# A change to a kernel

A Trainium2 kernel in raw Bass for eight cores. Each change is traced through the code before it is run; then its result is given, and at the end why.

## The inputs

From the reference program:

~~~python
kernel_name = 'mk_seq_postln_d1_jaxref_1024_9dcb24'
def setup_inputs(seed: int = 0):
    np.random.seed(seed)
    _w = jnp.asarray
    def _L0_attn_setup():
        import jax, jax.numpy as jnp
        import numpy as np
        B, S, D = (4, 2048, 1024)
        key = jax.random.key(seed)
        k1, k2 = jax.random.split(key)
        x = jax.random.normal(k1, (B, S, D), dtype=jnp.float32)
        W = jax.random.normal(k2, (2 * D, D), dtype=jnp.float32) * 0.02
        return {'x': x, 'W': W}
    _L0_attn_in = _L0_attn_setup()
    def _L0_ffn_setup():
        import jax, jax.numpy as jnp
        import numpy as np
        DIM = 1024
        def _reference_tuple_inner(x, W_r, W_k, W_v, mu_r, mu_k):
            B, T, C = x.shape
            x_prev = jnp.concatenate([jnp.zeros((B, 1, C), x.dtype), x[:, :-1, :]], axis=1)
            xr = mu_r * x + (1.0 - mu_r) * x_prev
            xk = mu_k * x + (1.0 - mu_k) * x_prev
            r = jax.nn.sigmoid(jnp.einsum('btc,dc->btd', xr, W_r))
            k = jnp.einsum('btc,dc->btd', xk, W_k)
            k_act = jnp.square(jax.nn.relu(k))
            out = r * jnp.einsum('btc,dc->btd', k_act, W_v)
            new_state = x[:, -1, :]
            return (out, new_state)
        key = jax.random.key(seed)
        ks = jax.random.split(key, 6)
        B, T, C = (8, 2048, DIM)
        x = jax.random.normal(ks[0], (B, T, C), dtype=jnp.float32)
        s = 1.0 / np.sqrt(C)
        W_r = jax.random.uniform(ks[1], (C, C), jnp.float32, -s, s)
        W_k = jax.random.uniform(ks[2], (C, C), jnp.float32, -s, s)
        W_v = jax.random.uniform(ks[3], (C, C), jnp.float32, -s, s)
        mu_r = jax.random.uniform(ks[4], (C,), jnp.float32)
        mu_k = jax.random.uniform(ks[5], (C,), jnp.float32)
        return {'x': x, 'W_r': W_r, 'W_k': W_k, 'W_v': W_v, 'mu_r': mu_r, 'mu_k': mu_k}
    _L0_ffn_in = _L0_ffn_setup()
    _d = {
        "L0_attn_x": _L0_attn_in["x"],
        "L0_attn_W": _L0_attn_in["W"],
        "L0_ffn_W_r": _L0_ffn_in["W_r"],
        "L0_ffn_W_k": _L0_ffn_in["W_k"],
        "L0_ffn_W_v": _L0_ffn_in["W_v"],
        "L0_ffn_mu_r": _L0_ffn_in["mu_r"],
        "L0_ffn_mu_k": _L0_ffn_in["mu_k"],
    }
    _x0 = _d["L0_attn_x"]
    _d["L0_attn_x"] = jax.random.normal(jax.random.fold_in(jax.random.key(seed), 1), (8, 2048, 1024), dtype=_x0.dtype)
    del _x0
    return _d
~~~

## The kernel

This version passes the check below. Lines that stand in the diff are not repeated here, as marked.

~~~python
import contextlib
import numpy as np
import concourse.bass as bass
import concourse.mybir as mybir
from concourse.bass_utils import run_bass_kernel_spmd
F32 = mybir.dt.float32
BF16 = mybir.dt.bfloat16
AF = mybir.ActivationFunctionType
ALU = mybir.AluOpType
AX = mybir.AxisListType
S, D = 2048, 1024
NCH = D // 128
NQ = S // 128
EPS = 1e-5
BASE = 16_416
KB = 1024
NST = 6
def build_program():
    nc = bass.Bass("TRN2", target_bir_lowering=False)
    def din(name, shape):
        return nc.dram_tensor(name, shape, F32, kind="ExternalInput").ap()
    x0_d = din("x0", [D, S])
    xtok_d = din("xtok", [S, D])
    wk_d, wv_d = din("wk", [D, D]), din("wv", [D, D])
    fr_d, fk_d, fv_d = din("fr", [D, D]), din("fk", [D, D]), din("fv", [D, D])
    mur_d, muk_d = din("mur", [128, NCH]), din("muk", [128, NCH])
    ident_d, mask_d = din("identm", [128, 128]), din("maskadd", [128, 128])
    y_d = nc.dram_tensor("y", [S, D], F32, kind="ExternalOutput").ap()
    x1_d = nc.dram_tensor("x1", [S, D], F32, kind="Internal").ap()
    x1t_d = nc.dram_tensor("x1t", [D, S], F32, kind="Internal").ap()
    def at(name, shape, dt, off):
        return nc.alloc_sbuf_tensor_at(name, shape, dt, offset=BASE + off, align_bytes=4).ap()
    def hilo(name, n, w, off):
        hi = at(name + "H", [128, n * w], BF16, off).rearrange("p (c w) -> p c w", w=w)
        lo = at(name + "L", [128, n * w], BF16, off + 2 * n * w).rearrange("p (c w) -> p c w", w=w)
        return hi, lo
    oA, oB, oC, oD, oE = 0, 32 * KB, 64 * KB, 96 * KB, 128 * KB
# ... lines 38 to 44 stand in the diff
    WK, WV = hilo("WK", 8, 1024, oD), hilo("WV", 8, 1024, oE)
    XP = [hilo("XP0", 8, 512, oF), hilo("XP1", 8, 512, oG), hilo("XP2", 8, 512, oF), hilo("XP3", 8, 512, oG)]
    XQ = [hilo("XQ0", 8, 512, oE + 16 * KB), hilo("XQ1", 8, 512, oG),
          hilo("XQ2", 8, 512, oE + 16 * KB), XP[3]]
    STG = [at(f"STG{i}", [128, 512], F32, oST + i * 2 * KB) for i in range(NST)]
# ... lines 50 to 62 stand in the diff
    IDN = at("IDN", [128, 128], F32, oM)
    MASK = at("MASK", [128, 128], F32, oM + 512)
    MUR = at("MUR", [128, NCH], F32, oM + 1024)
    MUK = at("MUK", [128, NCH], F32, oM + 1056)
    NEGM = at("NEGM", [128, 1], F32, oM + 1088)
    MX4 = at("MX4", [128, 4], F32, oM + 1104)
    Z4 = at("Z4", [128, 4], F32, oM + 1120)
    ZC = at("ZC", [128, 1], F32, oM + 1136)
    RZ = [at(f"RZ{i}", [128, 1], F32, oM + 1140 + 4 * i) for i in range(2)]
    BN = at("BN", [128, 12], F32, oM + 1152)
    MV = [at(f"MV{i}", [128, 2], F32, oM + 1200 + 8 * i) for i in range(2)]
    VE = [at(f"VE{i}", [128, 1], F32, oM + 1216 + 4 * i) for i in range(2)]
    RS = [at(f"RS{i}", [128, 1], F32, oM + 1224 + 4 * i) for i in range(2)]
    NEGH = at("NEGH", [128, 1], F32, oM + 1232)
    CONST0 = nc.alloc_sbuf_tensor_at("CONST0", [128, 1], F32, offset=BASE + oM + 1236, align_bytes=4)
    nc.const_aps.register(F32, 0.0, CONST0.ap())
    PS = [nc.alloc_psum_tensor(f"ps{i}", [128, 512], F32).ap() for i in range(8)]
    stack = contextlib.ExitStack()
    def sem(name):
        return stack.enter_context(nc.semaphore(name))
    ld_c = sem("ld_c")
    ld_st = [sem(f"ld_st{i}") for i in range(NST)]
    ld_z, st_x1, st_xt = ([sem(f"{n}{i}") for i in range(2)] for n in ("ld_z", "st_x1", "st_xt"))
    ld_xt = sem("ld_xt")
    ld_x1, st_y = ([sem(f"{n}{i}") for i in range(3)] for n in ("ld_x1", "st_y"))
    pe_p, pe_s, pe_t, pe_pv, pe_f = sem("pe_p"), sem("pe_s"), sem("pe_t"), sem("pe_pv"), sem("pe_f")
    v_step, v_st, v_p, v_pt = sem("v_step"), sem("v_st"), sem("v_p"), sem("v_pt")
    v_negm, v_z, v_var, v_x1 = sem("v_negm"), sem("v_z"), sem("v_var"), sem("v_x1")
    v_mx, v_mix, v_sq, v_ka = sem("v_mx"), sem("v_mix"), sem("v_sq"), sem("v_ka")
# ... lines 92 to 98 stand in the diff
        def ws(d, h, cc, w):
# ... lines 100 to 109 stand in the diff
            return xs((n - 32) // 8, cc, XP[(n - 32) // 8])
# ... lines 111 to 118 stand in the diff
    def G(q):
        return q // 4 + 1
    def first(q):
        return sum(G(p) for p in range(q + 1, NQ))
    def wid(q, g):
        return min(512, (q + 1) * 128 - g * 512)
    def t_p(q, g):
        return first(q) + 2 * max(0, NQ - 2 - q) + g
    def t_x(q, i):
        return (t_p(q - 1, 0) + G(q - 1) if q > 0 else 70) + i
# ... lines 129 to 137 stand in the diff
                sy.wait_ge(v_st, n - NST + 1)
            sy.dma_start(out=STG[n % NST], in_=chunk(n)[0]).then_inc(ld_st[n % NST], 16)
        for n in range(4):
            load(n)
        sy.dma_start(out=IDN, in_=ident_d).then_inc(ld_c, 16)
# ... lines 143 to 179 stand in the diff
            if n + 3 < 16:
                load_x1(n + 3)
        for i in range(3):
            sy.wait_ge(st_y[i], 16 * ((16 - i + 2) // 3))
    def gpsimd_program(gp):
        def load_z(q):
            gp.dma_start(out=Z[q % 2], in_=xtok_d[q * 128:(q + 1) * 128, :]).then_inc(ld_z[q % 2], 16)
# ... lines 187 to 192 stand in the diff
        load_z(14)
# ... lines 194 to 199 stand in the diff
                gp.wait_ge(a_xt, 2 * m + i + 1)
                dst = x1t_d[i * 512:(i + 1) * 512, q * 128:(q + 1) * 128].rearrange("(c p) s -> p c s", p=128)
                gp.dma_start(out=dst, in_=XTS[i].rearrange("p (c s) -> p c s", s=128)).then_inc(st_xt[i], 16)
# ... lines 203 to 226 stand in the diff
                        c = slice((4 * h + j) * 128, (4 * h + j + 1) * 128)
                        a = (WK[0][:, cc, c], WK[1][:, cc, c])
                        b = (x[0][:, cc, :], x[1][:, cc, :])
                    else:
                        a = tuple(y[:, cc, j * 128:(j + 1) * 128] for y in x)
                        b = tuple(y[:, cc, h * 512:(h + 1) * 512] for y in WV)
                    mm = triple(PS[(ss % 2) * 4 + j], a, b, cc == 0, cc == NCH - 1)
                    if cc == NCH - 1:
                        mm.then_inc(pe_p, 1)
        def scores(q):
            if q in (11, 7, 3):
                te.wait_ge(v_st, 72 + 8 * (2 - q // 4))
            x = XQ[q // 4]
            c = slice((q % 4) * 128, (q % 4 + 1) * 128)
            for g in range(G(q)):
                w = wid(q, g)
                if q < 15:
                    te.wait_ge(a_exp, first(q + 1) + g + 1)
                elif g < 3:
                    te.wait_ge(v_p, 60)
                else:
                    te.wait_ge(v_p, 64)
                for dc in range(NCH):
                    mm = triple(PS[g][:, 0:w], (x[0][:, dc, c], x[1][:, dc, c]),
                                (K[g][0][:, dc, 0:w], K[g][1][:, dc, 0:w]), dc == 0, dc == NCH - 1)
                mm.then_inc(pe_s, 1)
        def bank_free(e):
            if e < 2:
                te.wait_ge(v_p, 64)
            elif t_kind[e - 2][0] == "p":
                te.wait_ge(v_pt, t_kind[e - 2][1] + 1)
            else:
                te.wait_ge(a_xt, t_kind[e - 2][1] + 1)
        def flip_p(q, g):
            e = t_p(q, g)
            te.wait_ge(a_exp, first(q) + g + 1)
            bank_free(e)
            for j in range(wid(q, g) // 128):
                c = g * 512 + j * 128
                mm = te.transpose(PS[4 + e % 2][:, j * 128:(j + 1) * 128], PROB[:, c:c + 128], IDN)
            mm.then_inc(pe_t, 1)
        def flip_x(q, i):
            e = t_x(q, i)
            te.wait_ge(v_x1, NQ - q)
            bank_free(e)
            for j in range(4):
# ... lines 273 to 278 stand in the diff
            n = G(q)
            flip_p(q, 0)
            if n > 1:
# ... lines 282 to 287 stand in the diff
                if g == n - 1 and q < 15:
                    flip_x(q + 1, 0)
                if g == 0 and q < 15:
                    te.wait_ge(v_z, 15 - q)
                te.wait_ge(v_pt, first(q) + g + 1)
                pt = PT[(first(q) + g) % 2]
                nj = wid(q, g) // 128
                for j in range(nj):
                    ph, pl = pt[:, j * 128:(j + 1) * 128], pt[:, 512 + j * 128:512 + (j + 1) * 128]
                    vh, vl = V[g][0], V[g][1]
                    beg, end = g == 0 and j == 0, g == n - 1 and j == nj - 1
                    te.matmul(PS[6], ph, vh[:, j, 0:512], start=beg, stop=False)
                    te.matmul(PS[7], ph, vh[:, j, 512:1024], start=beg, stop=False)
                    te.matmul(PS[6], ph, vl[:, j, 0:512], start=False, stop=False)
                    te.matmul(PS[7], ph, vl[:, j, 512:1024], start=False, stop=False)
                    te.matmul(PS[6], pl, vh[:, j, 0:512], start=False, stop=end)
                    mm = te.matmul(PS[7], pl, vh[:, j, 512:1024], start=False, stop=end)
                    if j == nj - 1:
# ... lines 306 to 348 stand in the diff
        done = [0]
        def step(ins):
            ins.then_inc(v_step, 1)
            done[0] += 1
            ve.wait_ge(v_step, done[0])
        def minus(out, high, full):
            return ve.scalar_tensor_tensor(out, high, -1.0, full, op0=ALU.mult, op1=ALU.add)
        def low_st(a, b):
            for n in range(a, b):
                _, hi, lo = chunk(n)
                ve.wait_ge(a_st, n + 1)
                minus(lo, hi, STG[n % NST]).then_inc(v_st, 1)
        def low_p(ss):
            kind, h, tt = proj(ss)
            for j in range(4):
                ve.wait_ge(a_p, 4 * ss + j + 1)
                ps = PS[(ss % 2) * 4 + j]
                if kind == "K":
                    minus(K[tt][1][:, 4 * h + j, :], K[tt][0][:, 4 * h + j, :], ps).then_inc(v_p, 1)
                else:
                    c = slice(h * 512, (h + 1) * 512)
# ... lines 370 to 380 stand in the diff
        low_st(48, 56)
        for ss in range(4, 8):
            low_p(ss)
        low_st(56, 64)
        for ss in range(8, 16):
            low_p(ss)
        def row_max(q, g):
            w = wid(q, g)
            ve.wait_ge(pe_s, first(q) + g + 1)
            if g == G(q) - 1:
                d = PS[g][:, w - 128:w]
                step(ve.tensor_tensor(d, d, MASK, op=ALU.add))
            step(ve.reduce_max(MX4[:, g:g + 1], PS[g][:, 0:w], axis=AX.X))
        def neg_max(q):
            ve.reduce_max(NEGM, MX4[:, 0:G(q)], axis=AX.X, negate=True).then_inc(v_negm, 1)
        def low_p_t(q, g):
            k, w = first(q) + g, wid(q, g)
            ve.wait_ge(a_pt, k + 1)
            minus(PT[k % 2][:, 512:512 + w], PT[k % 2][:, 0:w],
                  PS[4 + t_p(q, g) % 2][:, 0:w]).then_inc(v_pt, 1)
        def inv_sum(q):
            ve.wait_ge(a_exp, first(q) + G(q))
            step(ve.reduce_sum(ZC, Z4[:, 0:G(q)], axis=AX.X))
            step(ve.tensor_scalar_mul(ZC, ZC, 2.0))
            step(ve.reciprocal(RZ[q % 2], ZC))
        def variance(m, src, eps):
            for h in range(2):
                st = ve.bn_stats(BN[:, 6 * h:6 * h + 6], src[:, h * 512:(h + 1) * 512])
            step(st)
            step(ve.bn_aggr(MV[m % 2], BN))
            ve.tensor_scalar_add(VE[m % 2], MV[m % 2][:, 1:2], eps).then_inc(v_var, 1)
        def normal(m, buf):
            ve.wait_ge(g_rs, m + 1)
            return ve.tensor_scalar(buf, buf, MV[m % 2][:, 0:1], RS[m % 2],
                                    op0=ALU.subtract, op1=ALU.mult)
        def attn_rows(q):
            ve.wait_ge(ld_z[q % 2], 16 * ((15 - q) // 2 + 1))
            ve.wait_ge(pe_pv, first(q) + G(q))
            z = Z[q % 2]
            ve.scalar_tensor_tensor(z[:, 0:512], PS[6], RZ[q % 2], z[:, 0:512],
                                    op0=ALU.mult, op1=ALU.add)
            ve.scalar_tensor_tensor(z[:, 512:1024], PS[7], RZ[q % 2], z[:, 512:1024],
                                    op0=ALU.mult, op1=ALU.add).then_inc(v_z, 1)
            ve.wait_ge(v_z, 16 - q)
# ... lines 425 to 442 stand in the diff
        neg_max(15)
        for q in range(15, -1, -1):
            low_p_t(q, 0)
            if G(q) > 1:
                low_p_t(q, 1)
            inv_sum(q)
            if q < 15:
                attn_rows(q + 1)
            if q > 0:
                row_max(q - 1, 0)
            if q < 15:
                normal(14 - q, Z[(q + 1) % 2]).then_inc(v_x1, 1)
            for g in range(1, G(q - 1) if q > 0 else 0):
                row_max(q - 1, g)
            if q > 0:
# ... lines 458 to 500 stand in the diff
                c = slice(h * 512, (h + 1) * 512)
# ... lines 502 to 508 stand in the diff
                step(ve.tensor_tensor(x1[:, c], x1[:, c], r, op=ALU.add))
                if h == 1:
                    variance(16 + n, x1, EPS)
# ... lines 512 to 522 stand in the diff
            for n in range(a, b):
                sc.wait_ge(ld_st[n % NST], 16 * (n // NST + 1))
                sc.copy(chunk(n)[1], STG[n % NST]).then_inc(a_st, 1)
        def high_p(ss):
            kind, h, tt = proj(ss)
            for j in range(4):
                sc.wait_ge(pe_p, 4 * ss + j + 1)
                ps = PS[(ss % 2) * 4 + j]
                if kind == "K":
# ... lines 532 to 542 stand in the diff
        high_st(48, 56)
        for ss in range(4, 8):
            high_p(ss)
        high_st(56, 64)
        for ss in range(8, 16):
            high_p(ss)
        def expo(q, g):
            w = wid(q, g)
            if g == 0:
                sc.wait_ge(v_negm, 16 - q)
            if q < 15:
                sc.wait_ge(pe_t, t_p(q + 1, g) + 1)
            sc.activation(out=PROB[:, g * 512:g * 512 + w], in_=PS[g][:, 0:w], func=AF.Exp,
                          bias=NEGM, scale=1.0, accum_out=Z4[:, g:g + 1]).then_inc(a_exp, 1)
        def high_p_t(q, g):
            k, w = first(q) + g, wid(q, g)
            sc.wait_ge(pe_t, t_p(q, g) + 1)
            if k >= 2:
                sc.wait_ge(pe_pv, k - 1)
            sc.copy(PT[k % 2][:, 0:w], PS[4 + t_p(q, g) % 2][:, 0:w]).then_inc(a_pt, 1)
        def rows_t(q):
            for i in range(2):
                sc.wait_ge(pe_t, t_x(q, i) + 1)
                if q < 15:
                    sc.wait_ge(st_xt[i], 16 * (15 - q))
                sc.copy(XTS[i], PS[4 + t_x(q, i) % 2]).then_inc(a_xt, 1)
# ... lines 569 to 575 stand in the diff
        for q in range(15, -1, -1):
            high_p_t(q, 0)
            if G(q) > 1:
                high_p_t(q, 1)
            for g in range(2):
                if q > 0 and g < G(q - 1):
                    expo(q - 1, g)
            for g in range(2, G(q)):
# ... lines 584 to 635 stand in the diff
        blk.tensor(tensor_program)
        blk.vector(vector_program)
        blk.scalar(scalar_program)
    stack.close()
    return nc
_NC_CACHE = []
def kernel(L0_attn_x, L0_attn_W, L0_ffn_W_r, L0_ffn_W_k, L0_ffn_W_v, L0_ffn_mu_r, L0_ffn_mu_k):
    x = np.asarray(L0_attn_x, dtype=np.float32)
    wat = np.asarray(L0_attn_W, np.float32)
    def flip(w):
        return np.ascontiguousarray(np.asarray(w, np.float32).T)
    def cols(m):
        return np.ascontiguousarray(np.asarray(m, np.float32).reshape(NCH, 128).T)
    mask = np.where(np.arange(128)[None, :] <= np.arange(128)[:, None], np.float32(0.0), np.float32(-1e30))
    if not _NC_CACHE:
        _NC_CACHE.append(build_program())
    nc = _NC_CACHE[0]
    shared = {"wk": flip(wat[:D]), "wv": flip(wat[D:]), "fr": flip(L0_ffn_W_r), "fk": flip(L0_ffn_W_k),
              "fv": flip(L0_ffn_W_v), "mur": cols(L0_ffn_mu_r), "muk": cols(L0_ffn_mu_k),
              "identm": np.eye(128, dtype=np.float32), "maskadd": mask.astype(np.float32)}
    in_maps = [dict(shared, x0=flip(x[b]), xtok=np.ascontiguousarray(x[b])) for b in range(8)]
    res = run_bass_kernel_spmd(nc, in_maps, core_ids=list(range(8)))
    return np.stack([np.asarray(r["y"]) for r in res.results], axis=0).astype(np.float32)
~~~

## The check

Each version is built for the chip and then run in the instruction-level simulator with its race detector on. The run must end, and the outputs must be finite and agree with the reference within bounds. A version can fail by a data race, a semaphore race, a deadlock, NaN or inf, wrong values, a read of memory that it has not written, or a refusal by the build. The simulator fills memory that was never written with NaN and refuses most reads of bytes that still belong to an earlier tile.

## Change 1, to the kernel above

~~~diff
--- before.py
+++ after.py
@@ -38,7 +38,8 @@
     oF = 160 * KB
     oG = oF + 16 * KB + 32
     oST = oG + 16 * KB
-    oM = oST + NST * 2 * KB
+    oX = oST + NST * 2 * KB
+    oM = oX + 2 * KB
     K = [hilo("K0", 8, 512, oA), hilo("K1", 8, 512, oB), hilo("K2", 8, 512, oC), hilo("K3", 8, 512, oE)]
     V = [hilo("V0", 4, 1024, oA + 16 * KB), hilo("V1", 4, 1024, oB + 16 * KB),
          hilo("V2", 4, 1024, oC + 16 * KB), hilo("V3", 4, 1024, oF)]
@@ -50,13 +51,13 @@
     PROB = at("PROB", [128, 2048], F32, oD)
     PT = [at(f"PT{i}", [128, 1024], BF16, oD + 8 * KB + i * 2 * KB) for i in range(2)]
     Z = [at(f"Z{i}", [128, 1024], F32, oD + 12 * KB + i * 4 * KB) for i in range(2)]
-    XTS = [at(f"XTS{i}", [128, 512], F32, oD + 20 * KB + i * 2 * KB) for i in range(2)]
-    MA = [at(f"MA{i}", [128, 512], F32, oD + 24 * KB + i * 2 * KB) for i in range(3)]
-    FR, FK, FV = hilo("FR", 8, 1024, oC), hilo("FK", 8, 1024, oB), hilo("FV", 8, 1024, oA)
-    XR, XK = hilo("XR", 8, 512, oE), hilo("XK", 8, 512, oG)
+    XTS = [at(f"XTS{i}", [128, 512], F32, oD + 24 * KB + i * 2 * KB) for i in range(2)]
+    MA = [at(f"MA{i}", [128, 512], F32, o) for i, o in enumerate((oD + 20 * KB, oD + 22 * KB, oX))]
+    FK, FR, FV = hilo("FK", 8, 1024, oC), hilo("FR", 8, 1024, oB), hilo("FV", 8, 1024, oA)
+    XK, XR = hilo("XK", 8, 512, oE), hilo("XR", 8, 512, oE + 16 * KB)
     X1T = at("X1T", [128, 8 * 513], F32, oF).rearrange("p (c w) -> p c w", w=513)
-    KA = hilo("KA", 8, 512, oD)
-    R = at("R", [128, 4 * 1024], F32, oE + 16 * KB).rearrange("p (c w) -> p c w", w=1024)
+    KA = hilo("KA", 8, 512, oG)
+    R = at("R", [128, 4 * 1024], F32, oD).rearrange("p (c w) -> p c w", w=1024)
     X1 = [at(f"X1_{i}", [128, 1024], F32, oD + 16 * KB + i * 4 * KB) for i in range(3)]
     KT = [at(f"KT{i}", [128, 512], F32, oD + 28 * KB + i * 2 * KB) for i in range(2)]
     MB = [at(f"MB{i}", [128, 512], F32, oST + i * 2 * KB) for i in range(3)]
@@ -92,7 +93,7 @@
     v_v, v_y, v_init = sem("v_v"), sem("v_y"), sem("v_init")
     a_st, a_p, a_pt, a_exp = sem("a_st"), sem("a_p"), sem("a_pt"), sem("a_exp")
     a_xt, a_mh, a_r, a_k, a_kh = sem("a_xt"), sem("a_mh"), sem("a_r"), sem("a_k"), sem("a_kh")
-    g_rs = sem("g_rs")
+    g_rs, g_d, g_zero = sem("g_rs"), sem("g_d"), sem("g_zero")
     def chunk(n):
         def xs(tt, cc, x):
             return x0_d[cc * 128:(cc + 1) * 128, tt * 512:(tt + 1) * 512], x[0][:, cc, :], x[1][:, cc, :]
@@ -100,10 +101,8 @@
             c = slice(h * 512, (h + 1) * 512)
             return d[cc * 128:(cc + 1) * 128, c], w[0][:, cc, c], w[1][:, cc, c]
         cc = n % 8
-        if n < 16:
-            return xs(0, n // 2, XP[0]) if n % 2 == 0 else ws(wk_d, 0, n // 2, WK)
         if n < 24:
-            return ws(wk_d, 1, cc, WK)
+            return xs(0, n // 3, XP[0]) if n % 3 == 0 else ws(wk_d, n % 3 - 1, n // 3, WK)
         if n < 40:
             return ws(wv_d, (n - 24) // 8, cc, WV)
         if n < 64:
@@ -111,8 +110,12 @@
         if n < 88:
             return xs(10 - n // 8, cc, XQ[10 - n // 8])
         w = (n - 88) // 16
-        return ws((fr_d, fk_d, fv_d)[w], (n - 88) // 8 % 2, cc, (FR, FK, FV)[w])
-    N_WR, N_WK, N_WV = 88, 104, 120
+        return ws((fk_d, fr_d, fv_d)[w], (n - 88) // 8 % 2, cc, (FK, FR, FV)[w])
+    N_WK, N_WR, N_WV, N_ALL = 88, 104, 120, 136
+    CASTS = {15: (64, 68), 14: (68, 72), 12: (72, 76), 11: (76, 80), 8: (80, 84), 7: (84, 88),
+             6: (88, 92), 5: (92, 96), 4: (96, 100), 3: (100, 104), 2: (104, 108), 1: (108, 112)}
+    MIXES = {9: (0, 3), 8: (3, 6), 7: (6, 8), 1: (8, 10), 0: (10, 13)}
+    TILES = {3: (0, 1), 2: (1, 2), 1: (2, 4), 0: (4, 6)}
     def proj(ss):
         tt, j = ss // 4, ss % 4
         return ("V" if (j >= 2) != (tt == 3) else "K"), j % 2, tt
@@ -129,9 +132,13 @@
     t_kind = {t_p(q, g): ("p", first(q) + g) for q in range(NQ) for g in range(G(q))}
     t_kind.update({t_x(q, i): ("x", 2 * (NQ - 1 - q) + i) for q in range(NQ) for i in range(2)})
     def mix_dst(n):
-        return (XR if n // 8 % 2 == 0 else XK), n % 8, (MUR if n // 8 % 2 == 0 else MUK)
+        return (XK if n // 8 % 2 == 0 else XR), n % 8, (MUK if n // 8 % 2 == 0 else MUR)
     def mtmp(n):
-        return MA if n < 16 else MB
+        return (MA if n < 24 else MB)[n % 3]
+    def bank(g):
+        return 1 + g % 3 if g < 8 else (3, 0, 6, 7, 1, 2, 4, 5)[g % 8]
+    def gate_tile(j):
+        return j % 4, j // 4
     def sync_program(sy):
         def load(n):
             if n >= NST:
@@ -143,37 +150,41 @@
         sy.dma_start(out=MASK, in_=mask_d).then_inc(ld_c, 16)
         sy.dma_start(out=MUR, in_=mur_d).then_inc(ld_c, 16)
         sy.dma_start(out=MUK, in_=muk_d).then_inc(ld_c, 16)
-        for n in range(4, 80):
+        for n in range(4, 86):
             load(n)
         def load_x1t(i):
             tt = 3 - i
             src = x1t_d.rearrange("(c p) s -> p c s", p=128)
+            for h in range(2):
+                sy.wait_ge(st_xt[h], 16 * min(16, 17 - 4 * tt))
             if tt > 0:
                 sy.dma_start(out=X1T, in_=src[:, :, tt * 512 - 1:(tt + 1) * 512]).then_inc(ld_xt, 16)
             else:
                 sy.dma_start(out=X1T[:, :, 1:513], in_=src[:, :, 0:512]).then_inc(ld_xt, 16)
         sy.wait_ge(pe_pv, first(12) + 4)
-        sy.wait_ge(st_xt[0], 16 * 5)
-        sy.wait_ge(st_xt[1], 16 * 5)
         load_x1t(0)
-        for n in range(80, 136):
+        for n in range(86, N_WV):
+            load(n)
+        sy.wait_ge(v_mix, 16)
+        load_x1t(1)
+        for n in range(N_WV, N_ALL):
             load(n)
         def load_x1(n):
             if n >= 3:
                 sy.wait_ge(st_y[n % 3], 16 * (n // 3))
             t = (3 - n // 4) * 4 + n % 4
             sy.dma_start(out=X1[n % 3], in_=x1_d[t * 128:(t + 1) * 128, :]).then_inc(ld_x1[n % 3], 16)
-        sy.wait_ge(v_mix, 16)
+        sy.wait_ge(v_mix, 24)
         for i in range(2):
             sy.wait_ge(st_x1[i], 16 * 8)
             sy.wait_ge(st_xt[i], 16 * 16)
         for n in range(3):
             load_x1(n)
         for n in range(16):
-            if n % 4 == 0 and n < 12:
-                i = n // 4 + 1
-                sy.wait_ge(v_mix, 16 * i)
-                load_x1t(i)
+            if n % 4 == 0 and 0 < n < 12:
+                i = n // 4
+                sy.wait_ge(v_mix, 16 * i + 16)
+                load_x1t(i + 1)
             t = (3 - n // 4) * 4 + n % 4
             sy.wait_ge(v_y, n + 1)
             sy.dma_start(out=y_d[t * 128:(t + 1) * 128, :], in_=X1[n % 3]).then_inc(st_y[n % 3], 16)
@@ -187,6 +198,15 @@
         def rstd(m):
             gp.wait_ge(v_var, m + 1)
             gp.tensor_tensor(RS[m % 2], VE[m % 2], NEGH, op=ALU.pow).then_inc(g_rs, 1)
+        def change(n):
+            cc = n % 8
+            if n % 16 == 0:
+                gp.wait_ge(ld_xt, 16 * (n // 16 + 1))
+            if n == 24:
+                gp.wait_ge(v_st, N_ALL)
+            if n >= 3:
+                gp.wait_ge(v_mix, n - 2)
+            gp.tensor_tensor(mtmp(n), X1T[:, cc, 1:513], X1T[:, cc, 0:512], op=ALU.subtract).then_inc(g_d, 1)
         gp.wait_ge(v_init, 1)
         gp.wait_ge(pe_p, 64)
         load_z(15)
@@ -194,6 +214,8 @@
         for q in range(15, -1, -1):
             m = 15 - q
             rstd(m)
+            if q == 0:
+                change(15)
             gp.wait_ge(v_x1, m + 1)
             gp.dma_start(out=x1_d[q * 128:(q + 1) * 128, :], in_=Z[q % 2]).then_inc(st_x1[q % 2], 16)
             for i in range(2):
@@ -203,24 +225,51 @@
             if q >= 2:
                 gp.wait_ge(st_x1[q % 2], 16 * (m // 2 + 1))
                 load_z(q - 2)
-        for n in range(16):
-            rstd(16 + n)
+            if q - 1 in MIXES:
+                for n in range(*MIXES[q - 1]):
+                    change(n)
+            if q == 1:
+                change(13)
+                change(14)
+        for i in range(4):
+            if i < 3:
+                if i == 2:
+                    gp.wait_ge(v_mix, 48)
+                    gp.memset(X1T[:, :, 0:1], 0.0).then_inc(g_zero, 1)
+                    gp.wait_ge(g_zero, 1)
+                for j in range(8):
+                    change(16 * (i + 1) + j)
+            for j in range(8):
+                if i < 3:
+                    change(16 * (i + 1) + 8 + j)
+                if j % 2 == 1:
+                    rstd(16 + 4 * i + j // 2)
     def tensor_program(te):
         def triple(out, a, b, at_first, at_last):
             te.matmul(out, a[0], b[0], start=at_first, stop=False)
             te.matmul(out, a[0], b[1], start=False, stop=False)
             return te.matmul(out, a[1], b[0], start=False, stop=at_last)
-        for ss in range(16):
+        def key_tile(j, cc, tt):
+            c = slice(j * 128, (j + 1) * 128)
+            return triple(PS[j], (WK[0][:, cc, c], WK[1][:, cc, c]),
+                          (XP[tt][0][:, cc, :], XP[tt][1][:, cc, :]), cc == 0, cc == NCH - 1)
+        for cc in range(NCH):
+            te.wait_ge(v_st, 3 * cc + 2)
+            for j in range(8):
+                if j == 4:
+                    te.wait_ge(v_st, 3 * cc + 3)
+                mm = key_tile(j, cc, 0)
+                if cc == NCH - 1:
+                    mm.then_inc(pe_p, 1)
+        for ss in range(2, 16):
             kind, h, tt = proj(ss)
             for cc in range(NCH):
-                if ss == 0:
-                    te.wait_ge(v_st, 2 * cc + 2)
-                elif ss < 4:
+                if ss < 4:
                     te.wait_ge(v_st, 8 + 8 * ss + cc + 1)
                 elif ss % 4 == 0:
                     te.wait_ge(v_st, 32 + 8 * tt + cc + 1)
                 for j in range(4):
-                    if cc == 0 and ss >= 2:
+                    if cc == 0:
                         te.wait_ge(v_p, 4 * (ss - 2) + j + 1)
                     x = XP[tt]
                     if kind == "K":
@@ -273,6 +322,53 @@
                 c = i * 512 + j * 128
                 mm = te.transpose(PS[4 + e % 2][:, j * 128:(j + 1) * 128], Z[q % 2][:, c:c + 128], IDN)
             mm.then_inc(pe_t, 1)
+        def ffn_tile(g):
+            i, j = g // 24, g % 24
+            ps = PS[bank(g)]
+            if j == 0:
+                te.wait_ge(v_mix, 16 * i + 8)
+                te.wait_ge(v_st, N_WK + 8)
+            elif j == 4:
+                te.wait_ge(v_st, N_WK + 16)
+            elif j == 8:
+                te.wait_ge(v_mix, 16 * i + 16)
+                te.wait_ge(v_st, N_WR + 8)
+            elif j == 12:
+                te.wait_ge(v_st, N_WR + 16)
+            elif j == 16:
+                te.wait_ge(v_ka, 8 * i + 8)
+                te.wait_ge(v_st, N_ALL)
+            if g < 3:
+                te.wait_ge(a_exp, first(4) + 2)
+            elif g < 9:
+                te.wait_ge(a_k, g - 2)
+            elif g == 9:
+                te.wait_ge(a_exp, 40)
+            elif g < 12:
+                te.wait_ge(v_z, 16)
+            elif g < 14:
+                te.wait_ge(a_k, g - 5)
+            elif g < 16:
+                te.wait_ge(a_xt, 32)
+            elif j < 8:
+                te.wait_ge(v_v, 8 * (i - 1) + j + 1)
+            elif j < 16:
+                te.wait_ge(a_k, 8 * i + j - 8 + 1)
+            else:
+                te.wait_ge(a_r, 8 * i + j - 16 + 1)
+            for cc in range(NCH):
+                if j < 8:
+                    a = tuple(y[:, cc, j * 128:(j + 1) * 128] for y in FK)
+                    b = tuple(y[:, cc, :] for y in XK)
+                elif j < 16:
+                    tc, h = gate_tile(j - 8)
+                    a = tuple(y[:, cc, tc * 128:(tc + 1) * 128] for y in XR)
+                    b = tuple(y[:, cc, h * 512:(h + 1) * 512] for y in FR)
+                else:
+                    a = tuple(y[:, cc, (j // 2 - 8) * 128:(j // 2 - 7) * 128] for y in KA)
+                    b = tuple(y[:, cc, (j % 2) * 512:(j % 2 + 1) * 512] for y in FV)
+                mm = triple(ps, a, b, cc == 0, cc == NCH - 1)
+            mm.then_inc(pe_f, 1)
         te.wait_ge(ld_c, 64)
         scores(15)
         for q in range(15, -1, -1):
@@ -282,6 +378,9 @@
                 flip_p(q, 1)
             if q > 0:
                 scores(q - 1)
+            if q in TILES:
+                for g in range(*TILES[q]):
+                    ffn_tile(g)
             for g in range(n):
                 if 1 <= g < n - 1:
                     flip_p(q, g + 1)
@@ -306,43 +405,9 @@
                         mm.then_inc(pe_pv, 1)
                     if g == n - 1 and j == 0 and q < 15:
                         flip_x(q + 1, 1)
-        for g in range(96):
-            i, j = g // 24, g % 24
-            ps = PS[g % 8]
-            if j == 0:
-                te.wait_ge(v_mix, 16 * i + 8)
-                te.wait_ge(v_st, N_WK)
-            elif j == 8:
-                te.wait_ge(v_mix, 16 * i + 16)
-                te.wait_ge(v_st, N_WV)
-            elif j == 16:
-                te.wait_ge(v_ka, 8 * i + 8)
-                te.wait_ge(v_st, N_WV + 16)
-            if g < 4:
-                te.wait_ge(a_exp, 40)
-            elif g < 6:
-                te.wait_ge(a_xt, 32)
-            elif g < 8:
-                te.wait_ge(v_z, 16)
-            elif j < 8:
-                te.wait_ge(v_v, 8 * (i - 1) + j + 1)
-            elif j < 16:
-                te.wait_ge(a_r, 8 * i + j - 8 + 1)
-            else:
-                te.wait_ge(a_k, 8 * i + j - 16 + 1)
-            for cc in range(NCH):
-                if j < 8:
-                    a = tuple(y[:, cc, (j // 2) * 128:(j // 2 + 1) * 128] for y in XR)
-                    b = tuple(y[:, cc, (j % 2) * 512:(j % 2 + 1) * 512] for y in FR)
-                elif j < 16:
-                    a = tuple(y[:, cc, (j - 8) * 128:(j - 7) * 128] for y in FK)
-                    b = tuple(y[:, cc, :] for y in XK)
-                else:
-                    a = tuple(y[:, cc, (j // 2 - 8) * 128:(j // 2 - 7) * 128] for y in KA)
-                    b = tuple(y[:, cc, (j % 2) * 512:(j % 2 + 1) * 512] for y in FV)
-                mm = triple(ps, a, b, cc == 0, cc == NCH - 1)
-            mm.then_inc(pe_f, 1)
-            if g == 1:
+        for g in range(6, 96):
+            ffn_tile(g)
+            if g == 8:
                 flip_x(0, 0)
                 flip_x(0, 1)
     def vector_program(ve):
@@ -370,11 +435,10 @@
                     minus(V[tt][1][:, j, c], V[tt][0][:, j, c], ps).then_inc(v_p, 1)
         ve.memset(NEGH, -0.5)
         ve.memset(CONST0.ap(), 0.0).then_inc(v_init, 1)
-        low_st(0, 24)
+        low_st(0, 34)
         low_p(0)
-        low_st(24, 32)
         low_p(1)
-        low_st(32, 40)
+        low_st(34, 40)
         low_p(2)
         low_st(40, 48)
         low_p(3)
@@ -425,18 +489,24 @@
             variance(15 - q, z, EPS / 4)
         def mix(n):
             _, cc, mu = mix_dst(n)
-            t = mtmp(n)
-            if n % 8 == 0 and n // 8 % 2 == 0:
-                ve.wait_ge(ld_xt, 16 * (n // 16 + 1))
-            if n > 0:
-                ve.wait_ge(v_mx, n)
-            step(ve.tensor_tensor(t[0], X1T[:, cc, 1:513], X1T[:, cc, 0:512], op=ALU.subtract))
-            ve.scalar_tensor_tensor(t[1 + n % 2], t[0], mu[:, cc:cc + 1], X1T[:, cc, 0:512],
+            ve.wait_ge(g_d, n + 1)
+            ve.scalar_tensor_tensor(mtmp(n), mtmp(n), mu[:, cc:cc + 1], X1T[:, cc, 0:512],
                                     op0=ALU.mult, op1=ALU.add).then_inc(v_mx, 1)
         def low_mix(n):
             dst, cc, _ = mix_dst(n)
             ve.wait_ge(a_mh, n + 1)
-            minus(dst[1][:, cc, :], dst[0][:, cc, :], mtmp(n)[1 + n % 2]).then_inc(v_mix, 1)
+            minus(dst[1][:, cc, :], dst[0][:, cc, :], mtmp(n)).then_inc(v_mix, 1)
+        def mixes(a, b):
+            for n in range(a, b):
+                mix(n)
+                if n > a:
+                    low_mix(n - 1)
+            low_mix(b - 1)
+        def key_rows(k):
+            ve.wait_ge(a_k, k + 1)
+            ve.tensor_tensor(KT[k % 2], KT[k % 2], KT[k % 2], op=ALU.mult).then_inc(v_sq, 1)
+            ve.wait_ge(a_kh, k + 1)
+            minus(KA[1][:, k % 8, :], KA[0][:, k % 8, :], KT[k % 2]).then_inc(v_ka, 1)
         ve.wait_ge(ld_c, 64)
         for g in range(4):
             row_max(15, g)
@@ -458,43 +528,35 @@
                 neg_max(q - 1)
             for g in range(2, G(q)):
                 low_p_t(q, g)
-            if q in (15, 14):
-                low_st(64 + 4 * (15 - q), 68 + 4 * (15 - q))
-            elif q in (11, 10):
-                low_st(72 + 4 * (11 - q), 76 + 4 * (11 - q))
-            elif q in (8, 7):
-                low_st(80 + 4 * (8 - q), 84 + 4 * (8 - q))
-                n0 = 4 * (8 - q)
-                mix(n0)
-                for n in range(n0 + 1, n0 + 4):
-                    mix(n)
-                    low_mix(n - 1)
-                low_mix(n0 + 3)
-            elif q in (6, 5):
-                low_st(N_WR + 8 * (6 - q), N_WR + 8 + 8 * (6 - q))
+            if q in CASTS:
+                low_st(*CASTS[q])
+            if q in TILES:
+                for k in range(*TILES[q]):
+                    key_rows(k)
+            if q in MIXES:
+                mixes(*MIXES[q])
         attn_rows(0)
+        mixes(13, 15)
+        key_rows(6)
         normal(15, Z[0]).then_inc(v_x1, 1)
+        mixes(15, 16)
+        key_rows(7)
         for i in range(4):
             for j in range(8):
+                if i > 0:
+                    if j == 0:
+                        n = 4 * i - 1
+                        normal(16 + n, X1[n % 3]).then_inc(v_y, 1)
+                    key_rows(8 * i + j)
+            for j in range(8):
                 if i == 0:
-                    low_st(N_WK + 2 * j, N_WK + 2 * j + 2)
-                elif j == 0:
-                    n = 4 * i - 1
-                    normal(16 + n, X1[n % 3]).then_inc(v_y, 1)
-                mix(16 * i + 8 + j)
-                if j > 0:
-                    low_mix(16 * i + 8 + j - 1)
-            low_mix(16 * i + 15)
-            for j in range(8):
-                k = 8 * i + j
-                if i == 0:
-                    low_st(N_WV + 2 * j, N_WV + 2 * j + 2)
-                ve.wait_ge(a_k, k + 1)
-                ve.tensor_tensor(KT[k % 2], KT[k % 2], KT[k % 2], op=ALU.mult).then_inc(v_sq, 1)
-                ve.wait_ge(a_kh, k + 1)
-                minus(KA[1][:, j, :], KA[0][:, j, :], KT[k % 2]).then_inc(v_ka, 1)
-            if i == 2:
-                ve.memset(X1T[:, :, 0:1], 0.0)
+                    low_st(N_WR + 8 + 3 * j, N_WR + 8 + 3 * j + 3)
+                if i < 3:
+                    mix(16 * (i + 1) + j)
+                    if j > 0:
+                        low_mix(16 * (i + 1) + j - 1)
+            if i < 3:
+                low_mix(16 * (i + 1) + 7)
             for j in range(8):
                 tc, h = j // 2, j % 2
                 n = 4 * i + tc
@@ -502,7 +564,8 @@
                 x1 = X1[n % 3]
                 r = R[:, tc, c]
                 ve.wait_ge(pe_f, 24 * i + 17 + j)
-                ve.tensor_tensor(r, r, PS[j], op=ALU.mult).then_inc(v_v, 1)
+                ve.wait_ge(a_r, 8 * i + 4 * h + tc + 1)
+                ve.tensor_tensor(r, r, PS[bank(24 * i + 16 + j)], op=ALU.mult).then_inc(v_v, 1)
                 if h == 0:
                     ve.wait_ge(ld_x1[n % 3], 16 * (n // 3 + 1))
                 ve.wait_ge(v_v, 8 * i + j + 1)
@@ -512,11 +575,11 @@
                 elif tc > 0:
                     normal(16 + n - 1, X1[(n - 1) % 3]).then_inc(v_y, 1)
                 if i < 3:
-                    mix(16 * (i + 1) + j)
+                    mix(16 * (i + 1) + 8 + j)
                     if j > 0:
-                        low_mix(16 * (i + 1) + j - 1)
+                        low_mix(16 * (i + 1) + 8 + j - 1)
             if i < 3:
-                low_mix(16 * (i + 1) + 7)
+                low_mix(16 * (i + 1) + 15)
         normal(31, X1[15 % 3]).then_inc(v_y, 1)
     def scalar_program(sc):
         def high_st(a, b):
@@ -532,11 +595,10 @@
                     sc.copy(K[tt][0][:, 4 * h + j, :], ps).then_inc(a_p, 1)
                 else:
                     sc.copy(V[tt][0][:, j, h * 512:(h + 1) * 512], ps).then_inc(a_p, 1)
-        high_st(0, 24)
+        high_st(0, 34)
         high_p(0)
-        high_st(24, 32)
         high_p(1)
-        high_st(32, 40)
+        high_st(34, 40)
         high_p(2)
         high_st(40, 48)
         high_p(3)
@@ -569,7 +631,25 @@
         def high_mix(n):
             dst, cc, _ = mix_dst(n)
             sc.wait_ge(v_mx, n + 1)
-            sc.copy(dst[0][:, cc, :], mtmp(n)[1 + n % 2]).then_inc(a_mh, 1)
+            sc.copy(dst[0][:, cc, :], mtmp(n)).then_inc(a_mh, 1)
+        def key_rows(k):
+            sc.wait_ge(pe_f, 24 * (k // 8) + k % 8 + 1)
+            if k >= 2:
+                sc.wait_ge(v_ka, k - 1)
+            sc.activation(out=KT[k % 2], in_=PS[bank(24 * (k // 8) + k % 8)], func=AF.Relu).then_inc(a_k, 1)
+            sc.wait_ge(v_sq, k + 1)
+            sc.copy(KA[0][:, k % 8, :], KT[k % 2]).then_inc(a_kh, 1)
+        def casts(q):
+            if q == 12:
+                sc.wait_ge(pe_s, first(12) + 4)
+            elif q == 8:
+                sc.wait_ge(pe_s, first(8) + 3)
+            elif q == 6:
+                sc.wait_ge(pe_pv, first(8) + 3)
+            elif q == 2:
+                sc.wait_ge(pe_pv, first(4) + 2)
+            if q in CASTS:
+                high_st(*CASTS[q])
         sc.wait_ge(v_init, 1)
         for g in range(4):
             expo(15, g)
@@ -584,52 +664,42 @@
                 high_p_t(q, g)
                 if g < G(q - 1):
                     expo(q - 1, g)
-            if q < 15:
+            if 3 < q < 15:
                 rows_t(q + 1)
-            if q in (15, 14):
-                high_st(64 + 4 * (15 - q), 68 + 4 * (15 - q))
-            elif q in (11, 10):
-                if q == 11:
-                    sc.wait_ge(pe_s, first(12) + 4)
-                high_st(72 + 4 * (11 - q), 76 + 4 * (11 - q))
-            elif q in (8, 7):
-                if q == 8:
-                    sc.wait_ge(pe_s, first(8) + 3)
-                high_st(80 + 4 * (8 - q), 84 + 4 * (8 - q))
-                for n in range(4 * (8 - q), 4 * (8 - q) + 4):
+            casts(q)
+            if q in TILES:
+                for k in range(*TILES[q]):
+                    key_rows(k)
+                rows_t(q + 1)
+            if q in MIXES:
+                for n in range(*MIXES[q]):
                     high_mix(n)
-            elif q in (6, 5):
-                if q == 6:
-                    sc.wait_ge(pe_pv, first(8) + 3)
-                high_st(N_WR + 8 * (6 - q), N_WR + 8 + 8 * (6 - q))
+        for n in (13, 14):
+            high_mix(n)
+        key_rows(6)
+        high_mix(15)
+        key_rows(7)
+        sc.wait_ge(pe_pv, 40)
         for i in range(4):
             for j in range(8):
+                if i > 0:
+                    key_rows(8 * i + j)
+            for j in range(8):
                 if i == 0:
-                    if j == 0:
-                        sc.wait_ge(pe_pv, first(4) + 2)
-                        sc.wait_ge(pe_s, 40)
-                    if j == 2:
-                        rows_t(0)
-                    high_st(N_WK + 2 * j, N_WK + 2 * j + 2)
-                high_mix(16 * i + 8 + j)
-                sc.wait_ge(pe_f, 24 * i + j + 1)
-                sc.activation(out=R[:, j // 2, (j % 2) * 512:(j % 2 + 1) * 512], in_=PS[j],
+                    high_st(N_WR + 8 + 3 * j, N_WR + 8 + 3 * j + 3)
+                tc, h = gate_tile(j)
+                sc.wait_ge(pe_f, 24 * i + 9 + j)
+                if i == 0 and j == 3:
+                    sc.wait_ge(st_x1[0], 16 * 8)
+                sc.activation(out=R[:, tc, h * 512:(h + 1) * 512], in_=PS[bank(24 * i + 8 + j)],
                               func=AF.Sigmoid).then_inc(a_r, 1)
-            for j in range(8):
-                k = 8 * i + j
-                if i == 0:
-                    high_st(N_WV + 2 * j, N_WV + 2 * j + 2)
-                    if j == 0:
-                        sc.wait_ge(st_x1[0], 16 * 8)
-                sc.wait_ge(pe_f, 24 * i + 9 + j)
-                if k >= 2:
-                    sc.wait_ge(v_ka, k - 1)
-                sc.activation(out=KT[k % 2], in_=PS[j], func=AF.Relu).then_inc(a_k, 1)
-                sc.wait_ge(v_sq, k + 1)
-                sc.copy(KA[0][:, j, :], KT[k % 2]).then_inc(a_kh, 1)
+                if i == 0 and j == 0:
+                    rows_t(0)
+                if i < 3:
+                    high_mix(16 * (i + 1) + j)
             if i < 3:
                 for j in range(8):
-                    high_mix(16 * (i + 1) + j)
+                    high_mix(16 * (i + 1) + 8 + j)
     with nc.Block() as blk:
         blk.sync(sync_program)
         blk.gpsimd(gpsimd_program)
~~~

### Trace

1. Hunks in order.
 - Layout: `oX` (2 KB) is added. `XTS`, `MA`, `FK/FR`, `XK/XR`, `KA` and `R` move.
 - Semaphores `g_d` and `g_zero` are added.
 - Chunks 0..23 become x, wk h0, wk h1 triples. FK now precedes FR.
 - Tables `CASTS`, `MIXES`, `TILES`, `bank` and `gate_tile` are added.
 - Sync: new load split, and `load_x1t` waits on `st_xt`.
 - GpSimd: `change(n)` and a memset of X1T column 0.
 - Tensor: the first eight key tiles are fused, and `ffn_tile` is partly hoisted into q=3..0.
 - Vector and scalar: casts, mixes and key rows are rearranged to match.

2. Space. oM = 206·1024+32 = 210976. CONST0 ends at 210976+1240 = 212216, and with BASE 16416 that is 228632. The partition has 229376, so 744 bytes remain.

3. First phase. Does PE read both weight halves after their casts? At cc, `te.wait_ge(v_st, 3 * cc + 2)` covers chunks 3cc and 3cc+1. Before j=4, 3cc+3 covers h1. cc=7 needs 24. Both cast engines run `(0, 34)` without needing PE, so there is no cycle. ss=2 needs v_st 25..32 and ss=3 needs 33..40, cast after `low_p(1)`. Banks 0..7 receive pe_p 1..8, as `high_p(0)` and `high_p(1)` expect.

4. Casts over live buffers. G totals 40.
 - XQ1 over XP3 (oG): `pe_s` first(12)+4 = 16, after scores(12).
 - XQ0 over XQ2: first(8)+3, after scores(8).
 - FK over K2/V2: pe_pv first(8)+3.
 - FR over K1/V1: pe_pv first(4)+2 = 36.
 - FV over K0/V0 starts at chunk 120, after `sc.wait_ge(pe_pv, 40)`.
 The v_st values 72, 80 and 88 required by scores 11, 7 and 3 are reached at q=14, 11 and 7, each before the need.

5. XR at oE+16 KB overlaps XQ0, which scores(3..0) read. Can `high_mix(8)` at q=1 overtake scores(0)? Scalar has already run `expo(0,0)` in that iteration. It waits v_negm 16, which follows row_max(0,0) and pe_s 40. XK replaces K3 from q=9, past scores(12). KA at oG starts at q=3, and XQ1's last reader, scores(4), ran in iteration 5.

6. X1T load 0 needs 17-12 = 5 rows per `st_xt`, q=15..11; rows_t(11) runs at scalar q=10. `rows_t` waits the previous store before refilling XTS[i], so two DMAs never share that count. pe_pv first(12)+4 frees V3 at oF. Chunks 86 and 87 follow, before the q=7 cast needs them.

7. `change(n)` needs v_mix n-2, so low_mix(n-3), the last reader of the same `mtmp` slot, is done. GpSimd q=10 issues changes 0..2, after a_xt from rows_t(10). Scalar issues that at q=9 ahead of `high_mix(0)`, so it does not block. At gp q=1 come changes 10..14. Number 13 waits v_mix 11, produced in vector q=0, whose `normal(14)` needs only rstd(14) from the start of gp q=1. Scalar runs rows_t(1) before `high_mix(10)`. Change 15 comes after rstd(15) and before the v_x1 16 wait, with v_mix 13 coming from `mixes(13, 15)`.

8. Hoisted tiles. Tile 0 at PE q=3 needs v_mix 8 (q=7) and v_st 96 (q=5). Banks 1..3 are no longer score banks for q≤3, and `te.wait_ge(a_exp, first(4) + 2)` covers their last exp. Tile 3 waits a_k 1, tile 5 a_k 3, tile 7 a_k 5, each the previous user of its bank. Tile 4 needs v_st 104, cast at q=3. At q=0 tiles 4 and 5 precede flip_x(1,·). Scalar also runs key_rows(4,5) before rows_t(1), so the orders agree.

9. Banks after that. Tile 8 takes bank 3, last tile 5, a_k 6. Tile 9 takes bank 0, a_exp 40. Tiles 10 and 11 take banks 6 and 7, v_z 16. Tiles 12 and 13 take banks 1 and 2, last tiles 6 and 7, a_k 7 and 8. Tiles 14 and 15 take banks 4 and 5, a_xt 32. Tile 16 reuses bank 3 after a_r 1. Since 24 is divisible by 8, tile g≥16 follows g-8: a_r, v_v and a_k name exactly that tile's reader. For g=24, v_v 1 names tile 16.

10. Tail deadlock question: tile 8 waits v_mix 16 before flip_x(0). Vector needs key_rows(6), then normal(15), then mix 15; scalar's order is high_mix 13, 14, key 6, high_mix 15, key 7. Tiles 6 and 7 precede tile 8. It closes. Load 119 needs v_st 114; `low_st(112,115)` is before mix(16), whose ld_xt 32 comes from the load after v_mix 16.

11. R at oD covers PROB, PT and Z0. Scalar holds pe_pv 40 for the first two. R tile j=3 begins at 12 KB, and `sc.wait_ge(st_x1[0], 16 * 8)` precedes it. flip_x(0)'s read of Z0 was awaited through pe_t in rows_t(0). X1_1 overlays MA[0..1]: loads wait v_mix 24, and n≥24 uses MB. Does MB meet live STG? `gp.wait_ge(v_st, N_ALL)` at n=24 answers it. X1_2 over XTS waits st_xt 256.

12. Output loop. The vector multiplies R[tc,h] after a_r 8i+4h+tc+1, matching gate_tile j=4h+tc. rstd(16) on gp follows changes 24 and 25, needing v_mix 22 and 23, already met. Change 27 needs v_mix 25 from vector j=1, ahead of rstd(17). Last trip i=3: GpSimd issues only rstd 28..31. R's reuse at i+1 follows key_rows, whose v_sq comes after the vector's prior output loop. KA's reuse waits pe_f 24i+1, after all earlier output tiles.

13. X1T reloads: i=1 after v_mix 16, then v_mix 32 and 48. Sync reaches n=4 after v_y 4, which vector gives before mix(32). The last load writes columns 1..512 while GpSimd zeros column 0; these are disjoint, and both follow v_mix 48. `gp.wait_ge(g_zero, 1)` orders the zero before change(48), and vector mix inherits it through g_d.

14. Values: mix n//8 even uses MUK with XK, odd MUR with XR. Key tiles read FK and XK, gates XR and FR, outputs KA and FV. GpSimd touches SBUF only.

15. Forecast: no fault is found on the printed lines. The riskiest new access is the mix into XR over XQ0 at q=1, closed by `sc.wait_ge(v_negm, 16 - q)` in expo(0,0). The cross-engine order around tiles 6 to 9 also runs to the end. A pass is expected.

Verdict before the run: it passes the check (chance of passing: 88 in 100).

### Result

The version passed the check. It also gave the right result on a Trainium2 chip.

## Why change 1 passed

A near version failed with a data race:

~~~text
RaceCondition: Single-core race (core 0)
READ(X1T_103) without proper synchronization with prior op WRITE(X1T_103) which is Pool instruction #141, but this READ is only synchronized with Pool instructions through #140.
Prior Instruction I-768 :  PL Memset out=[dt.float32@X1T_103_set:[[4104, 128], [513, 8]]] mode=Const constant=0 
Current Instruction I-771 :  PL TensorTensor out=[dt.float32@MB0_112_set:[[512, 128], [1, 512]]] in=[dt.float32@X1T_103_set+1:[[4104, 128], [1, 512]], dt.float32@X1T_103_set:[[4104, 128], [1, 512]]] op=AluOpType.subtract  update:S[g_d]++1
~~~

From that version to this one:

~~~diff
--- before.py
+++ after.py
@@ -94,5 +94,5 @@
     a_st, a_p, a_pt, a_exp = sem("a_st"), sem("a_p"), sem("a_pt"), sem("a_exp")
     a_xt, a_mh, a_r, a_k, a_kh = sem("a_xt"), sem("a_mh"), sem("a_r"), sem("a_k"), sem("a_kh")
-    g_rs, g_d = sem("g_rs"), sem("g_d")
+    g_rs, g_d, g_zero = sem("g_rs"), sem("g_d"), sem("g_zero")
     def chunk(n):
         def xs(tt, cc, x):
@@ -236,5 +236,6 @@
                 if i == 2:
                     gp.wait_ge(v_mix, 48)
-                    gp.memset(X1T[:, :, 0:1], 0.0)
+                    gp.memset(X1T[:, :, 0:1], 0.0).then_inc(g_zero, 1)
+                    gp.wait_ge(g_zero, 1)
                 for j in range(8):
                     change(16 * (i + 1) + j)
@@ -564,4 +565,5 @@
                 r = R[:, tc, c]
                 ve.wait_ge(pe_f, 24 * i + 17 + j)
+                ve.wait_ge(a_r, 8 * i + 4 * h + tc + 1)
                 ve.tensor_tensor(r, r, PS[bank(24 * i + 16 + j)], op=ALU.mult).then_inc(v_v, 1)
                 if h == 0:
~~~

The riskiest place is column 0 of X1T for the first time block, the last one loaded. GpSimd zeroes it with `gp.memset(X1T[:, :, 0:1], 0.0)`, and GpSimd's own `change(48)` then reads `X1T[:, cc, 0:512]`, which includes that column. The passing version puts `.then_inc(g_zero, 1)` on the memset and `gp.wait_ge(g_zero, 1)` before the reads. Vector's mix reads the same column only after `ve.wait_ge(g_d, n + 1)`, so it inherits the order.

The near version had no such increment or wait. The diff also adds `ve.wait_ge(a_r, 8 * i + 4 * h + tc + 1)`, which orders Vector's read of R after Scalar's sigmoid write. In the last block (i = 3), for j = 1 the output tile behind pe_f had waited only for a_r 8i+2, while R[0, 1] needs a_r 8i+5. The message does not report that pair. It names another pair: the Memset I-768 (Pool instruction #141) and the subtract I-771, synchronized only through #140. The deciding rule shows in the message: on GpSimd one queue does not order a write before a later read, and a completion wait or an explicit drain is needed. The Trainium skill's GPSIMD Engine Reference agrees that consecutive Pool instructions are no barrier between cores. Here both operands start at partition 0 and span 128 partitions, so each core reads what it wrote itself. The near version's effect on a chip was not run.

In the passing version the preceding `gp.wait_ge(v_mix, 48)` also keeps the memset behind the old block's readers.

The trace in hindsight. The forecast was right. Step 13 decided it: it names `gp.wait_ge(g_zero, 1)` and the inheritance through g_d.

Step 3 is false in "ss=3 needs 33..40, cast after `low_p(1)`": `low_st(0, 34)` already gives v_st 33 and 34, and only 35..40 come after it.

Step 7 is false in "with v_mix 13 coming from `mixes(13, 15)`": v_mix 13 comes from `low_mix(12)`, the end of `MIXES` entry `0: (10, 13)`; `mixes(13, 15)` gives 14 and 15.

Neither changes the verdict. The pass settles the doubts about hang and bank reuse in steps 8 to 10.

To carry over. When work moves to GpSimd in raw Bass, check each GpSimd read of bytes that an earlier GpSimd instruction wrote for a wait that covers that write's completion, or an explicit drain, and check that consumers on other engines inherit it.
